# A change to a kernel

A Trainium2 kernel in raw Bass. Each change is traced through the code before it is run; then its result is given, and at the end why.

## The inputs

From the reference program:

~~~python
kernel_name = 'mk_vit_tower_d2_tok_img1024_r4_707bb9'
~~~

The reference program's inputs, by name, type and shape:

~~~text
x: float32 [16, 256, 256, 1]
L0_tok_Wa: float32 [1024, 1]
L0_tok_ba: float32 [1]
L0_tok_Wd1: float32 [3072, 3]
L0_tok_bd1: float32 [3]
L0_tok_Wd2: float32 [12288, 3]
L0_tok_bd2: float32 [3]
L0_tok_Wd3: float32 [49152, 3]
L0_tok_bd3: float32 [3]
L0_attn_Wq: float32 [256, 256]
L0_attn_bq: float32 [256]
L0_attn_Wk: float32 [256, 256]
L0_attn_bk: float32 [256]
L0_attn_Wv: float32 [256, 256]
L0_attn_bv: float32 [256]
L0_ffn_gate_w: float32 [8, 256]
L0_ffn_gate_b: float32 [8]
L0_ffn_w1: float32 [8, 256, 1024]
L0_ffn_b1: float32 [8, 1024]
L0_ffn_w3: float32 [8, 256, 1024]
L0_ffn_b3: float32 [8, 1024]
L0_ffn_w2: float32 [8, 512, 256]
L0_ffn_b2: float32 [8, 256]
L0_ffn_sw1: float32 [256, 1024]
L0_ffn_sb1: float32 [1024]
L0_ffn_sw3: float32 [256, 1024]
L0_ffn_sb3: float32 [1024]
L0_ffn_sw2: float32 [512, 256]
L0_ffn_sb2: float32 [256]
L1_attn_ln1_g: float32 [256]
L1_attn_ln1_b: float32 [256]
L1_attn_ln2_g: float32 [256]
L1_attn_ln2_b: float32 [256]
L1_attn_time_decay: float32 [256]
L1_attn_time_first: float32 [256]
L1_attn_time_mix_k: float32 [256]
L1_attn_time_mix_v: float32 [256]
L1_attn_time_mix_r: float32 [256]
L1_attn_att_Wk: float32 [256, 256]
L1_attn_att_Wv: float32 [256, 256]
L1_attn_att_Wr: float32 [256, 256]
L1_attn_att_Wo: float32 [256, 256]
L1_attn_cm_k: float32 [256]
L1_attn_cm_r: float32 [256]
L1_attn_ffn_Wk: float32 [1024, 256]
L1_attn_ffn_Wr: float32 [256, 256]
L1_attn_ffn_Wv: float32 [256, 1024]
L1_ffn_w_up: float32 [1024, 256]
L1_ffn_w_down: float32 [256, 1024]
~~~

## The kernel

This version passes the check below. Parts that the changes do not touch are left out, as marked.

~~~python
from contextlib import ExitStack
import concourse.bass as bass
from concourse import mybir
F32 = mybir.dt.float32
F32R = mybir.dt.float32r
ALU = mybir.AluOpType
ACT = mybir.ActivationFunctionType
AX = mybir.AxisListType
P = 128
B, S, D = 16, 256, 256
KT = D // P
NT = B * S // P
BT = 4
NB = NT // BT
# ... lines 15 to 19 left out
E, TOPK, I = 8, 2, 512
# ... lines 21 to 24 left out
def ds(start, size):
    return bass.ds(start, size)
# ... lines 27 to 36 left out
class TileStats:
    PER = 2 * BT + 3
# ... lines 39 to 43 left out
    def block(self, dve, rows, mv, i):
        base = self.PER * i
        dve.wait_ge(self.done, base)
        dve.memset(self.tick[:, 0:1], 0.0).then_inc(self.done, 1)
        for t in range(BT):
            dve.bn_stats(self.stats[:, t], rows[:, ds(BT * i + t, 1)]).then_inc(self.done, 1)
        dve.wait_ge(self.done, base + BT + 1)
        dve.memset(self.tick[:, 1:2], 0.0).then_inc(self.done, 1)
        for t in range(BT):
            dve.bn_aggr(self.mean_var[:, t], self.stats[:, t]).then_inc(self.done, 1)
        dve.wait_ge(self.done, base + 2 * BT + 2)
        dve.tensor_scalar(mv[:, ds(BT * i, BT)], self.mean_var[:], 1.0, None, ALU.mult).then_inc(self.done, 1)
    def finish(self, dve):
        dve.wait_ge(self.done, self.PER * NB)
def split_matmuls(pe, out, weights, moving, first=True, last=True):
    n = len(weights)
    for k in range(n):
        (w_hi, w_lo), (m_hi, m_lo) = weights[k], moving[k]
        pe.matmul(out, w_hi, m_hi, start=(first and k == 0), stop=False)
        pe.matmul(out, w_hi, m_lo, start=False, stop=False)
        mm = pe.matmul(out, w_lo, m_hi, start=False, stop=(last and k == n - 1))
    return mm
# ... lines 66 to 73 left out
def wavelet_stage(chip, x, wd, wa, bias, h_rows, slot_x, consts):
# ... lines 75 to 78 left out
    with ExitStack() as ctx:
        def sb(name, shape, dt=F32):
            return ctx.enter_context(nc.sbuf_tensor(name, shape, dt))
# ... lines 82 to 117 left out
        with nc.Block() as block:
# ... lines 119 to 159 left out
            def _(dve):
# ... lines 161 to 168 left out
                for q in range(NQ):
                    dve.wait_ge(s_img[q], 16)
                    for n in range(3):
                        src = img[:, q] if n == 0 else avg[n - 1][:, q]
                        R, C = ROWS[n], COLS[n]
                        rows = src.rearrange("p (r two) c -> p r two c", two=2)
# ... lines 175 to 266 left out
def attention_stage(chip, a):
# ... lines 268 to 270 left out
    Q, K, V = 0, 1, 2
    ORDER = (K, V, Q)
    with ExitStack() as ctx:
        def sb(name, shape, dt=F32):
            return ctx.enter_context(nc.sbuf_tensor(name, shape, dt))
        def ps(name, shape):
            return ctx.enter_context(nc.psum_tensor(name, shape, F32))
# ... lines 278 to 308 left out
        p_j = [[ps(f"p_j{n}{r}", [P, BLK]) for r in range(2)] for n in range(2)]
        p_o = ps("p_o", [P, BT, D])
        p_n = ps("p_n", [P, 512])
        BANK = {K: 0, V: 1, Q: 0}
# ... lines 313 to 321 left out
        s_tr = sem("transposed")
# ... lines 323 to 325 left out
        s_pj = sem("projected")
# ... lines 327 to 344 left out
        s_y = sem("y_ready")
# ... lines 346 to 348 left out
        with nc.Block() as block:
# ... lines 350 to 359 left out
            def _(pe):
# ... lines 361 to 374 left out
                def transposes(i):
                    pe.wait_ge(s_xn, BT * (i + 1))
                    for kt in range(KT):
                        pe.wait_ge(s_lo, KT * i + kt)
                        for t in range(BT):
                            mm = pe.transpose(p_t[:, t * P:(t + 1) * P], xn[:, t, kt * P:(kt + 1) * P], chip.ident[:, :])
                        mm.then_inc(s_tr, 1)
# ... lines 382 to 388 left out
                def back(i):
# ... lines 390 to 414 left out
            def _(act):
                act.wait_ge(s_var, 1)
                act.activation(rstd[:, :], rstd[:, :], ACT.Sqrt).then_inc(s_std, 1)
                def front(i):
                    for kt in range(KT):
                        act.wait_ge(s_tr, KT * i + kt + 1)
                        act.activation(chip.x_block(chip.x_hi, kt, i), p_t[:, :].rearrange("p (b s) -> p b s", b=BI), ACT.Copy).then_inc(s_hi, 1)
                        act.wait_ge(s_nq, i)
                        act.activation(x_full[:, kt], p_t[:, :], ACT.Copy).then_inc(s_xf, 1)
                def back(i):
# ... lines 425 to 461 left out
            def _(dve):
# ... lines 463 to 481 left out
                def front(i):
                    dve.wait_ge(s_tr, KT * i)
                    for t in range(BT):
                        dve.tensor_scalar(xn[:, t:t + 1], chip.h[:, ds(BT * i + t, 1)], chip.mv[:, ds(BT * i + t, 1), 0], rstd[:, ds(BT * i + t, 1)],
                                          ALU.subtract, ALU.mult).then_inc(s_xn, 1)
                    for kt in range(KT):
                        dve.wait_ge(s_hi, KT * i + kt + 1)
                        dve.wait_ge(s_xf, KT * i + kt + 1)
                        dve.tensor_tensor(chip.x_block(chip.x_lo, kt, i), p_t[:, :].rearrange("p (b s) -> p b s", b=BI),
                                          chip.x_block(chip.x_hi, kt, i).bitcast(F32), ALU.subtract).then_inc(s_lo, 1)
                def back(i):
# ... lines 493 to 577 left out
class Routing:
    def __init__(self, nc, ctx):
        def sb(name, shape, dt=F32):
            return ctx.enter_context(nc.sbuf_tensor(name, shape, dt))
# ... lines 582 to 584 left out
def gate_stage(chip, a, route, xn):
    nc = chip.nc
    with ExitStack() as ctx:
        def sb(name, shape, dt=F32):
            return ctx.enter_context(nc.sbuf_tensor(name, shape, dt))
        def ps(name, shape):
            return ctx.enter_context(nc.psum_tensor(name, shape, F32))
# ... lines 592 to 598 left out
        before = sb("before", [P, E, E])
# ... lines 600 to 618 left out
        base = sb("first_block", [P, E])
# ... lines 620 to 636 left out
        s_xa = sem("g_later_set")
        s_tr = sem("g_transposed")
# ... lines 639 to 795 left out
class ExpertBuffers:
    def __init__(self, nc, ctx, tag):
        def sb(name, shape, dt=F32):
            return ctx.enter_context(nc.sbuf_tensor(name + tag, shape, dt))
        def ps(name, shape):
            return ctx.enter_context(nc.psum_tensor(name + tag, shape, F32))
# ... lines 802 to 815 left out
        self.p_y = ps("p_y", [P, BT, D])
# ... lines 817 to 832 left out
def pe_half(pe, u, s, n, j, hf, weights, x, first=False):
# ... lines 834 to 850 left out
def act_inner(act, u, s, n, j, bias):
    for hf in range(2):
# ... lines 853 to 855 left out
        if hf == 0:
            act.wait_ge(s.gm, NJ * n + j + 1)
            act.wait_ge(s.hm, NJ * n + j)
            act.activation(u.sg[:, :], u.g[:, :], ACT.Sigmoid, scale=SWIGLU_ALPHA).then_inc(s.sg, 1)
    act.wait_ge(s.hm, NJ * n + j + 1)
    act.wait_ge(s.w2[j], n)
    act.activation(u.hid_hi[:, j], u.hid[:, j % 2], ACT.Copy).then_inc(s.hh, 1)
# ... lines 863 to 887 left out
def shared_expert_stage(chip, a, route, xn, slot_x):
    nc = chip.nc
    with ExitStack() as ctx:
# ... lines 891 to 897 left out
        with nc.sbuf_tensor("raw_s", [P, KT * 4 * P], F32) as raw, nc.Block() as block:
# ... lines 899 to 910 left out
            def _(act):
                for j, (hi, _, _) in enumerate(chunks):
                    act.wait_ge(s_ld, 32 + 16 * j)
                    act.activation(hi, raw[:, :], ACT.Copy).then_inc(s_hi, 1)
# ... lines 915 to 921 left out
        with nc.Block() as block:
# ... lines 923 to 929 left out
            def _(pe):
                def x(i):
                    return [(chip.x_block(chip.x_hi, k, i), chip.x_block(chip.x_lo, k, i)) for k in range(KT)]
                def body(i, more):
                    for j in range(1, NJ):
                        pe_half(pe, u, s, i, j, 0, NJ, x(i))
                        pe_half(pe, u, s, i, j, 1, NJ, x(i))
                        pe_down(pe, u, s, i, j - 1, 1)
                    if more:
                        pe_half(pe, u, s, i + 1, 0, 0, NJ, x(i + 1))
                    pe_down(pe, u, s, i, NJ - 1, 1)
                    if more:
                        pe_half(pe, u, s, i + 1, 0, 1, NJ, x(i + 1))
# ... lines 943 to 948 left out
            def _(act):
                with act.Fori(0, NB, 1) as i:
# ... lines 951 to 953 left out
            def _(dve):
                with dve.Fori(0, NB, 1) as i:
# ... lines 956 to 958 left out
                    for t in range(BT):
                        h = chip.h[:, ds(BT * i + t, 1)]
                        dve.tensor_tensor(h, h, u.p_y[:, t:t + 1], ALU.add).then_inc(s.out, 1)
def routed_experts_stage(chip, a, route, slot_x, slot_y):
    nc = chip.nc
    with ExitStack() as ctx:
        def sb(name, shape, dt=F32):
            return ctx.enter_context(nc.sbuf_tensor(name, shape, dt))
# ... lines 967 to 983 left out
        s_tr = sem("slots_transposed")
        s_xh = sem("slots_hi_ready")
        s_xl = sem("slots_lo_ready")
        s_y = [sem(f"y_stored{r}") for r in range(2)]
        with nc.Block() as block:
            @block.sync
            def _(sp):
                def expert_of(n):
                    return sp.value_load(route.expert[0:1, ds(n, 1)], min_val=0, max_val=E - 1)
                def load_rows(n, first=False):
                    e = expert_of(n)
                    if not first:
                        sp.wait_ge(s_tr, KT * n)
# ... lines 997 to 1008 left out
                def store(n, parity):
                    sp.wait_ge(s.out, BT * (n + 1))
                    sp.dma_start(slot_y[ds(n * BLK, BLK), :].rearrange("(t p) d -> p t d", p=P), y_out[:, parity]).then_inc(s_y[parity], 16)
# ... lines 1012 to 1015 left out
                with sp.Fori(0, NRB // 2 - 1, 1) as m:
# ... lines 1017 to 1022 left out
                for parity in range(2):
                    sp.wait_ge(s_y[parity], 16 * (NRB // 2))
            @block.gpsimd
            def _(pool):
# ... lines 1027 to 1032 left out
                with pool.Fori(0, NRB, 1) as n:
                    split(n)
            @block.tensor
            def _(pe):
                def x(n):
                    return [(x_hi[:, k, ds(n % 2, 1)], x_lo[:, k, ds(n % 2, 1)]) for k in range(KT)]
                def transposes(n):
                    pe.wait_ge(s_x, 16 * (n + 1))
                    pe.wait_ge(s_xl, KT * n)
                    for kt in range(KT):
                        for t in range(BT):
                            mm = pe.transpose(p_t[kt][:, t * P:(t + 1) * P], x_in[:, t, kt * P:(kt + 1) * P], chip.ident[:, :])
                        mm.then_inc(s_tr, 1)
                def half(n, j, hf, first=False):
                    pe_half(pe, u, s, n, j, hf, NJ * n + j + 1, x(n), first)
                def body(n, more):
                    for j in range(1, NJ):
                        half(n, j, 0)
                        half(n, j, 1)
                        pe_down(pe, u, s, n, j - 1, n + 1)
                        if more and j == 1:
                            transposes(n + 1)
                    if more:
                        pe.wait_ge(s_xl, KT * (n + 2))
                        half(n + 1, 0, 0)
                    pe_down(pe, u, s, n, NJ - 1, n + 1)
                    if more:
                        half(n + 1, 0, 1)
                transposes(0)
                pe.wait_ge(s_xl, KT)
                half(0, 0, 0, first=True)
                half(0, 0, 1, first=True)
                with pe.Fori(0, NRB - 1, 1) as n:
                    body(n, True)
                body(NRB - 1, False)
            @block.scalar
            def _(act):
                def high13(n, j):
                    act.wait_ge(s_r13[j], 16 * (n + 1))
                    act.wait_ge(s.c13, NJ * n)
                    act.activation(u.w13_hi[:, j], w13_raw[:, j], ACT.Copy).then_inc(s_h13, 1)
                def high2(n):
                    act.wait_ge(s_r2, 16 * (n + 1))
                    act.activation(u.w2_hi[:], w2_raw[:], ACT.Copy).then_inc(s_h2, 1)
                def rows(n):
                    for kt in range(KT):
                        act.wait_ge(s_tr, KT * n + kt + 1)
                        act.activation(x_hi[:, kt, ds(n % 2, 1)], p_t[kt][:, :].unsqueeze(1), ACT.Copy).then_inc(s_xh, 1)
                def body(n, more):
                    def bias(j, q):
                        return b13[:, ds(n % 2, 1), 4 * j + q]
                    act.wait_ge(s_b, 16 * (n + 1))
                    for j in range(NJ):
                        act_inner(act, u, s, n, j, bias)
                        if more:
                            high13(n + 1, j)
                            if j == 1:
                                rows(n + 1)
                    act.wait_ge(s.w2[NJ - 1], n + 1)
                    if more:
                        high2(n + 1)
                rows(0)
# ... lines 1095 to 1097 left out
                with act.Fori(0, NRB - 1, 1) as n:
                    body(n, True)
                body(NRB - 1, False)
            @block.vector
            def _(dve):
                def rows(n):
                    for kt in range(KT):
                        dve.wait_ge(s_xh, KT * n + kt + 1)
                        dve.tensor_tensor(x_lo[:, kt, ds(n % 2, 1)], p_t[kt][:, :].unsqueeze(1), x_hi[:, kt, ds(n % 2, 1)].bitcast(F32),
                                          ALU.subtract).then_inc(s_xl, 1)
                def body(n, parity, more):
                    def bias(j, q):
                        return b13[:, ds(n % 2, 1), 4 * j + q]
                    dve.wait_ge(s_b, 16 * (n + 1))
                    for j in range(NJ):
                        dve_inner(dve, u, s, n, j, bias)
                        if more and j == 1:
                            rows(n + 1)
                    dve.wait_ge(s.w2[NJ - 1], n + 1)
                    dve.wait_ge(s_y[parity], 16 * (n // 2) if isinstance(n, int) else 8 * (n - parity))
                    for t in range(BT):
                        dve.tensor_copy(y_out[:, parity, t], u.p_y[:, t]).then_inc(s.out, 1)
                rows(0)
                with dve.Fori(0, NRB // 2 - 1, 1) as m:
                    body(2 * m, 0, True)
                    body(2 * m + 1, 1, True)
                body(NRB - 2, 0, True)
                body(NRB - 1, 1, False)
def combine_stage(chip, route, slot_y):
    nc = chip.nc
    RING = 8
    with ExitStack() as ctx:
        sem = stage_semaphores(nc, ctx)
        rows = ctx.enter_context(nc.sbuf_tensor("expert_rows", [P, RING, TOPK, D], F32))
        s_got = [sem(f"rows_gathered{r}") for r in range(RING)]
        s_add = sem("rows_added")
        with nc.Block() as block:
            @block.gpsimd
            def _(pool):
                for t in range(NT):
                    if t >= RING:
                        pool.wait_ge(s_add, TOPK * (t - RING + 1))
                    for c in range(TOPK):
                        pool.indirect_dma_start(rows[:, t % RING, c], None, slot_y, bass.IndirectOffsetOnAxis(ap=route.slot[:, c, t:t + 1], axis=0)).then_inc(s_got[t % RING], 16)
            @block.vector
            def _(dve):
                for t in range(NT):
                    dve.wait_ge(s_got[t % RING], 16 * TOPK * (t // RING + 1))
                    for c in range(TOPK):
                        if c:
                            dve.wait_ge(s_add, TOPK * t + c)
                        dve.scalar_tensor_tensor(out=chip.h[:, t], in0=rows[:, t % RING, c], scalar=route.weight[:, c, t:t + 1], in1=chip.h[:, t],
                                                 op0=ALU.mult, op1=ALU.add).then_inc(s_add, 1)
                dve.wait_ge(s_add, TOPK * NT)
def ring_block(part, kt, i, first=1):
# ... lines 1153 to 1155 left out
def time_mix_stage(chip, a, x1, mv1):
    nc = chip.nc
    KV = 3
    NO_STATE = -1e38
    with ExitStack() as ctx:
        def sb(name, shape, dt=F32):
            return ctx.enter_context(nc.sbuf_tensor(name, shape, dt))
        def ps(name, shape):
            return ctx.enter_context(nc.psum_tensor(name, shape, F32))
# ... lines 1165 to 1167 left out
        wm_hi = sb("wm_hi", [P, KT, 2, KV, D], F32R)
        wm_lo = sb("wm_lo", [P, KT, 2, KV, D], F32R)
# ... lines 1170 to 1172 left out
        one_m = sb("one_m", [P, KT, KV])
# ... lines 1174 to 1180 left out
        x1_stats = TileStats("x1_stats", sb, sem)
        with nc.sbuf_tensor("wm_raw", [P, KT, KV, D], F32) as w_raw, nc.sbuf_tensor("wo_raw", [P, KT, D], F32) as wo_raw, \
                nc.sbuf_tensor("wm_f", [P, KT, 2, KV, D], F32) as w_f, nc.Block() as block:
            @block.sync
            def _(sp):
                for dst, src in ((vecs[:], a["mix_vecs"].rearrange("(k p) v -> p k v", p=P)),
                                 (w_raw[:], a["w_kvr"].rearrange("(k p) (v o) -> p k v o", p=P, v=KV)),
                                 (wo_raw[:], a["w_o"].rearrange("(k p) o -> p k o", p=P))):
                    sp.dma_start(dst, src).then_inc(s_vec, 16)
# ... lines 1190 to 1196 left out
            def _(dve):
                with dve.Fori(0, NB, 1) as i:
# ... lines 1199 to 1206 left out
                dve.tensor_scalar(one_m[:], vecs[:, :, 0:KV], -1.0, 1.0, ALU.mult, ALU.add).then_inc(s_pd, 1)
# ... lines 1208 to 1210 left out
                for k in range(KT):
                    for v in range(KV):
                        dve.tensor_scalar(w_f[:, k, 0, v], w_raw[:, k, v], vecs[:, k, v:v + 1], None, ALU.mult).then_inc(s_pd, 1)
                        dve.tensor_scalar(w_f[:, k, 1, v], w_raw[:, k, v], one_m[:, k, v:v + 1], None, ALU.mult).then_inc(s_pd, 1)
                dve.wait_ge(s_pd, 6 + 2 * KT * KV)
                dve.tensor_copy(wm_hi[:].rearrange("p k m v d -> p (k m v d)"), w_f[:].rearrange("p k m v d -> p (k m v d)")).then_inc(s_pd, 1)
                dve.tensor_copy(wo_hi[:], wo_raw[:]).then_inc(s_pd, 1)
                dve.wait_ge(s_pd, 6 + 2 * KT * KV + 2)
# ... lines 1219 to 1225 left out
        key, val, gate = pair("key", [P, BLK]), pair("val", [P, BLK]), pair("gate", [P, BLK])
        top = pair("top_state", [P, BI, S + 1])
        keep, add = pair("keep", [P, BLK]), pair("add", [P, BLK])
        mix = pair("mix", [P, 2, BLK])
        addv = pair("addv", [P, BLK])
        num_s, den_s = pair("num_state", [P, BI, S + 1]), pair("den_state", [P, BI, S + 1])
        rw_hi = sb("rw_hi", [P, KT, BLK], F32R)
        rw_lo = sb("rw_lo", [P, KT, BLK], F32R)
# ... lines 1234 to 1240 stand in the diff
        s_xa = sem("xa_ready")
        s_xh = sem("xa_hi_ready")
        s_xl = sem("xa_lo_ready")
        s_pj = sem("kvr_projected")
        s_kv = sem("kvr_kept")
        s_top = sem("top_scanned")
        s_kd = sem("keep_exponent")
# ... lines 1248 to 1256 left out
        s_nd = sem("num_den_chain")
# ... lines 1258 to 1262 left out
        s_rw = sem("rwkv_ready")
        s_rh = sem("rwkv_hi_ready")
        s_rl = sem("rwkv_lo_ready")
        s_y = sem("wo_applied")
        s_xu = sem("x1_updated")
        s_zero = sem("initial_states")
        with nc.Block() as block:
            @block.tensor
# ... lines 1271 to 1320 stand in the diff
                        act.wait_ge(s_ad, KT * i + m + 1)
# ... lines 1322 to 1348 stand in the diff
                    for m in range(KT):
                        pool.wait_ge(s_ae, KT * i + m + 1)
                        pool.tensor_tensor(addv[m][:, :], add[m][:, :], val[m][:, :], ALU.mult).then_inc(s_av, 1)
                    for m in range(KT):
# ... lines 1353 to 1366 stand in the diff
                    dve.memset(top[m][:, :, 0:1], NO_STATE).then_inc(s_zero, 1)
# ... lines 1368 to 1382 stand in the diff
                        before, after = top[m][:, :, 0:S], top[m][:, :, 1:]
                        dve.wait_ge(s_kv, 6 * i + KV * m + 1)
                        for b in range(BI):
                            dve.tensor_tensor_scan(top[m][:, b, 1:], decay[:, m:m + 1].to_broadcast([P, S]), key[m][:, b * S:(b + 1) * S],
                                                   initial=NO_STATE, op0=ALU.add, op1=ALU.max).then_inc(s_top, 1)
                        dve.wait_ge(s_top, BI * (two + m + 1))
                        dve.scalar_tensor_tensor(out=by_image(keep[m][:, :]), in0=before, scalar=decay[:, m:m + 1], in1=after,
                                                 op0=ALU.add, op1=ALU.subtract).then_inc(s_kd, 1)
                        dve.scalar_tensor_tensor(out=by_image(mix[m][:, 1]), in0=by_image(key[m][:, :]), scalar=u, in1=before,
                                                 op0=ALU.add, op1=ALU.subtract).then_inc(s_ch, 1)
                        dve.wait_ge(s_ch, 2 * (two + m) + 1)
# ... lines 1394 to 1399 stand in the diff
                        for b in range(BI):
                            dve.tensor_tensor_scan(den_s[m][:, b, 1:], keep[m][:, b * S:(b + 1) * S], add[m][:, b * S:(b + 1) * S],
                                                   initial=0.0, op0=ALU.mult, op1=ALU.add).then_inc(s_sc, 1)
                        dve.wait_ge(s_av, two + m + 1)
# ... lines 1404 to 1420 stand in the diff
                        base = 2 * (two + m)
                        dve.wait_ge(s_y0, two + m + 1)
                        dve.wait_ge(s_dn, two + m + 1)
                        dve.tensor_tensor(mix[m][:, 0], mix[m][:, 0], key[m][:, :], ALU.mult).then_inc(s_nw, 1)
                        dve.wait_ge(s_nw, base + 1)
                        dve.scalar_tensor_tensor(out=mix[m][:, 0], in0=mix[m][:, 0], scalar=2.0, in1=key[m][:, :], op0=ALU.subtract, op1=ALU.mult).then_inc(s_nw, 1)
# ... lines 1427 to 1443 stand in the diff
    NH = 4 * D // P
    with ExitStack() as ctx:
        def sb(name, shape, dt=F32):
            return ctx.enter_context(nc.sbuf_tensor(name, shape, dt))
        def ps(name, shape):
            return ctx.enter_context(nc.psum_tensor(name, shape, F32))
# ... lines 1450 to 1463 left out
        with nc.sbuf_tensor("wk_raw", [P, KT, NH * P], F32) as wk_raw, nc.sbuf_tensor("wv_raw", [P, NH, D], F32) as wv_raw, \
                nc.sbuf_tensor("wr_raw", [P, KT, D], F32) as wr_raw, nc.Block() as block:
            @block.sync
            def _(sp):
                for dst, src in ((vecs[:], a["cm_vecs"].rearrange("(k p) v -> p k v", p=P)),
# ... lines 1469 to 1471 left out
                    sp.dma_start(dst, src).then_inc(s_vec, 16)
            @block.scalar
            def _(act):
# ... lines 1475 to 1477 left out
                act.activation(wk_hi[:], wk_raw[:], ACT.Copy).then_inc(s_pa, 1)
                act.activation(wv_hi[:], wv_raw[:], ACT.Copy).then_inc(s_pa, 1)
                act.activation(wr_hi[:], wr_raw[:], ACT.Copy).then_inc(s_pa, 1)
            @block.vector
            def _(dve):
                dve.tensor_scalar(rstd[:, :], mv1[:, :, 1], LN_EPS, None, ALU.add).then_inc(s_pd, 1)
# ... lines 1484 to 1502 left out
        gate = sb("gate2", [P, BT, D])
# ... lines 1504 to 1506 left out
        p_y = ps("p_y2", [P, BT, D])
        p_r = ps("p_r2", [P, BT, D])
        s_xn = sem("xn2_ready")
        s_tr = sem("transposed2")
# ... lines 1511 to 1514 left out
        s_xl = sem("x2_lo_ready")
# ... lines 1516 to 1526 left out
        with nc.Block() as block:
            @block.tensor
            def _(pe):
                def transposes(i):
                    pe.wait_ge(s_xn, BT * (i + 1))
                    for kt in range(KT):
                        for t in range(BT):
                            mm = pe.transpose(p_t[kt][:, t * P:(t + 1) * P], xn[:, t, kt * P:(kt + 1) * P], chip.ident[:, :])
                        mm.then_inc(s_tr, 1)
                def up(i, j, first):
                    if j >= 2 or not first:
                        pe.wait_ge(s_po, NH * i + j - 1)
                    if j == 0:
                        pe.wait_ge(s_xl, 2 * KT * (i + 1))
                    split_matmuls(pe, p_u[j % 2][:, :], [(wk_hi[:, k, j * P:(j + 1) * P], wk_lo[:, k, j * P:(j + 1) * P]) for k in range(KT)],
                                  [(xk_hi[:, k, ds(i % 2, 1)], xk_lo[:, k, ds(i % 2, 1)]) for k in range(KT)]).then_inc(s_up, 1)
                def down(i, j, first=False):
# ... lines 1544 to 1546 left out
                    for t in range(BT):
                        hi, lo = hid_hi[:, j, t * P:(t + 1) * P], hid_lo[:, j, t * P:(t + 1) * P]
                        pe.matmul(p_y[:, t], hi, wv_hi[:, j], start=(j == 0 and t % 2 == 0), stop=False, skip_group_check=True)
                        pe.matmul(p_y[:, t], hi, wv_lo[:, j], start=False, stop=False, skip_group_check=True)
                        mm = pe.matmul(p_y[:, t], lo, wv_hi[:, j], start=False, stop=(j == NH - 1), skip_group_check=True)
                    mm.then_inc(s_dn[j], 1)
                def gates(i, first):
                    if not first:
                        pe.wait_ge(s_g, 2 * i)
                    for t in range(BT):
                        mm = split_matmuls(pe, p_r[:, t], [(xr_hi[:, k, t * P:(t + 1) * P], xr_lo[:, k, t * P:(t + 1) * P]) for k in range(KT)],
# ... lines 1558 to 1560 left out
                def body(i, first=False, last=False):
                    for j in range(NH):
                        up(i, j, first)
                        if j >= 2:
                            down(i, j - 2, first)
                        elif not first:
                            down(i - 1, NH + j - 2)
                        if j == 1:
                            gates(i, first)
                        if j == 4 and not last:
                            transposes(i + 1)
                transposes(0)
                body(0, first=True)
                with pe.Fori(1, NB - 1, 1) as i:
                    body(i)
                body(NB - 1, last=True)
# ... lines 1577 to 1579 left out
            def _(act):
                def rows(i, first=False):
                    if not first:
                        act.wait_ge(s_mx, 2 * KT * i)
                    for kt in range(KT):
                        act.wait_ge(s_tr, KT * i + kt + 1)
                        act.activation(xc[:, kt, :, 1:1 + S], by_image(p_t[kt][:, :]), ACT.Identity, bias=vecs[:, kt, 3:4], scale=vecs[:, kt, 2:3]).then_inc(s_xc, 1)
                    act.wait_ge(s_xc, KT * (i + 1))
                    for kt in range(KT):
                        for v in range(2):
                            act.activation(by_image(old[:, v, kt]), xc[:, kt, :, 0:S], ACT.Copy, scale=one_m[:, kt, v:v + 1]).then_inc(s_old, 1)
                def high_parts(i, first=False):
                    if not first:
                        act.wait_ge(s_r, 2 * i)
                    for kt in range(KT):
                        for v in range(2):
                            act.wait_ge(s_mx, 2 * KT * i + 2 * kt + v + 1)
                            dst = xk_hi[:, kt, ds(i % 2, 1)] if v == 0 else xr_hi[:, kt:kt + 1]
                            act.activation(dst, mixed[:, v, kt:kt + 1], ACT.Copy).then_inc(s_xh, 1)
                def gates(i, first):
                    if not first:
                        act.wait_ge(s_h, BT * i)
                    for n in range(2):
                        act.wait_ge(s_r, 2 * i + n + 1)
                        act.activation(gate[:, 2 * n:2 * n + 2], p_r[:, 2 * n:2 * n + 2], ACT.Sigmoid).then_inc(s_g, 1)
                def high(i, j, first=False):
# ... lines 1606 to 1608 left out
                    act.activation(hid_hi[:, j], sqr[:, j % 2], ACT.Copy).then_inc(s_hh, 1)
                def body(i, first=False, last=False):
                    for j in range(NH):
# ... lines 1612 to 1617 left out
                        elif not first:
# ... lines 1619 to 1621 left out
                        if not last:
                            if j == 4:
                                rows(i + 1)
                            if j == 5:
                                high_parts(i + 1)
                rows(0, first=True)
                high_parts(0, first=True)
                body(0, first=True)
                with act.Fori(1, NB - 1, 1) as i:
                    body(i)
                body(NB - 1, last=True)
                high(NB - 1, NH - 1)
            @block.gpsimd
            def _(pool):
                with pool.Fori(0, NB, 1) as i:
                    for kt in range(KT):
                        for v in range(2):
                            pool.wait_ge(s_xh, 2 * KT * i + 2 * kt + v + 1)
                            hi = xk_hi[:, kt, ds(i % 2, 1)] if v == 0 else xr_hi[:, kt:kt + 1]
                            dst = xk_lo[:, kt, ds(i % 2, 1)] if v == 0 else xr_lo[:, kt:kt + 1]
                            pool.tensor_tensor(dst, mixed[:, v, kt:kt + 1], hi.bitcast(F32), ALU.subtract).then_inc(s_xl, 1)
                    for t in range(BT):
                        tile = ds(BT * i + t, 1)
                        pool.tensor_tensor(chip.h[:, tile], chip.h[:, tile], x1[:, tile], ALU.add).then_inc(s_hx, 1)
            @block.vector
            def _(dve):
                def rows(i, first=False):
                    if not first:
                        dve.wait_ge(s_tr, KT * i)
                    for t in range(BT):
                        tile = ds(BT * i + t, 1)
                        dve.tensor_scalar(xn[:, t:t + 1], x1[:, tile], mv1[:, tile, 0], rstd[:, tile], ALU.subtract, ALU.mult).then_inc(s_xn, 1)
                def mixes(i, first=False):
                    if not first:
                        dve.wait_ge(s_xl, 2 * KT * i)
# ... lines 1657 to 1664 left out
                def results(i):
                    dve.wait_ge(s_g, 2 * (i + 1))
                    dve.wait_ge(s_dn[NH - 1], i + 1)
                    for t in range(BT):
                        dve.tensor_tensor(gate[:, t], gate[:, t], p_y[:, t], ALU.mult).then_inc(s_ry, 1)
                    dve.wait_ge(s_hx, BT * (i + 1))
                    for t in range(BT):
                        h = chip.h[:, ds(BT * i + t, 1)]
                        dve.wait_ge(s_ry, BT * i + t + 1)
                        dve.tensor_tensor(h, h, gate[:, t:t + 1], ALU.add).then_inc(s_h, 1)
# ... lines 1675 to 1677 left out
                def body(i, first=False, last=False):
                    for j in range(NH):
# ... lines 1680 to 1685 left out
                        elif not first:
                            low(i - 1, NH - 1)
                        if j == 1 and not first:
                            results(i - 1)
                        if j == 2 and not last:
                            rows(i + 1)
# ... lines 1692 to 1695 left out
                rows(0, first=True)
                mixes(0, first=True)
                body(0, first=True)
                with dve.Fori(1, NB - 1, 1) as i:
                    body(i)
                body(NB - 1, last=True)
                low(NB - 1, NH - 1)
                results(NB - 1)
                statistics(NB - 1)
                stats.finish(dve)
def ternary_stage(chip, a, out):
# ... lines 1707 to 1709 left out
    with ExitStack() as ctx:
        def sb(name, shape, dt=F32):
            return ctx.enter_context(nc.sbuf_tensor(name, shape, dt))
        def ps(name, shape):
            return ctx.enter_context(nc.psum_tensor(name, shape, F32))
# ... lines 1715 to 1726 left out
        with nc.sbuf_tensor("up_raw", [P, KT, NH * P], F32) as up_raw, nc.sbuf_tensor("down_raw", [P, NH, D], F32) as down_raw, \
                nc.sbuf_tensor("above", [P, KT * NH * P], F32) as above, nc.sbuf_tensor("below", [P, KT * NH * P], F32) as below, \
                nc.sbuf_tensor("abs_sum", [P, 2], F32) as abs_sum, nc.sbuf_tensor("limits", [P, 2, 2], F32) as limits, \
                nc.psum_tensor("total", [P, 2], F32) as total, nc.Block() as block:
            @block.sync
            def _(sp):
                for dst, src in ((up_raw[:], a["w_up"].rearrange("(k p) o -> p k o", p=P)),
                                 (down_raw[:], a["w_down"].rearrange("(k p) o -> p k o", p=P)), (ones[:], a["ones"])):
                    sp.dma_start(dst, src).then_inc(s_ld, 16)
# ... lines 1736 to 1744 left out
            def _(dve):
# ... lines 1746 to 1760 left out
                for k, (raw, dst) in enumerate(((up_raw, w_up), (down_raw, w_down))):
# ... lines 1762 to 1766 left out
                    dve.tensor_tensor(dst[:].rearrange("p a b -> p (a b)"), above[:, :], below[:, :], ALU.subtract).then_inc(s_pd, 1)
# ... lines 1768 to 1776 left out
        p_y = ps("p_y3", [P, BT, D])
        p_s = ps("p_s3", [P, BT])
        s_xn = sem("xn3_ready")
        s_tr = sem("transposed3")
        s_xh = sem("x3_hi_ready")
        s_xl = sem("x3_lo_ready")
# ... lines 1783 to 1793 left out
        with nc.Block() as block:
# ... lines 1795 to 1801 left out
            def _(pe):
                def transposes(i):
                    pe.wait_ge(s_xn, BT * (i + 1))
                    pe.wait_ge(s_xl, KT * i)
                    for kt in range(KT):
                        for t in range(BT):
                            mm = pe.transpose(p_t[kt][:, t * P:(t + 1) * P], xn[:, t, kt * P:(kt + 1) * P], chip.ident[:, :])
                        mm.then_inc(s_tr, 1)
# ... lines 1810 to 1831 left out
                def back(i):
                    pe.wait_ge(s_xl, KT * (i + 1))
                    up(i, 0)
                    for j in range(1, NH):
                        up(i, j)
                        down(i, j - 1)
                    down(i, NH - 1)
# ... lines 1839 to 1844 left out
            def _(act):
                def front(i):
                    for kt in range(KT):
                        act.wait_ge(s_tr, KT * i + kt + 1)
                        act.activation(ring_block(x_hi, kt, i), by_image(p_t[kt][:, :]), ACT.Copy).then_inc(s_xh, 1)
                def back(i):
                    def high(j):
                        act.wait_ge(s_ge, NH * i + j + 1)
                        act.wait_ge(s_dn[j], i)
                        act.activation(hid_hi[:, j], act_out[:, j % 2], ACT.Copy).then_inc(s_hh, 1)
                    for j in range(NH):
                        act.wait_ge(s_up, NH * i + j + 1)
                        act.wait_ge(s_hl, NH * i + max(j - 1, 0))
                        act.wait_ge(s_sq, NH * i + max(j - 1, 0))
                        act.activation(act_out[:, j % 2], p_u[j % 2][:, :], ACT.Gelu).then_inc(s_ge, 1)
                        high(j)
                    act.wait_ge(s_ss, NH * (i + 1))
                    act.wait_ge(s_h, BT * i)
                    act.activation(rms[:, :], p_s[:, :], ACT.Sqrt, scale=1.0 / (NH * P)).then_inc(s_rt, 1)
# ... lines 1864 to 1876 left out
            def _(dve):
                def front(i):
                    dve.wait_ge(s_tr, KT * i)
                    for t in range(BT):
                        tile = ds(BT * i + t, 1)
                        dve.tensor_scalar(xn[:, t:t + 1], chip.h[:, tile], chip.mv[:, tile, 0], scale[:, tile], ALU.subtract, ALU.mult).then_inc(s_xn, 1)
                    for kt in range(KT):
                        dve.wait_ge(s_xh, KT * i + kt + 1)
                        dve.tensor_tensor(ring_block(x_lo, kt, i), by_image(p_t[kt][:, :]), ring_block(x_hi, kt, i).bitcast(F32), ALU.subtract).then_inc(s_xl, 1)
                def back(i):
# ... lines 1887 to 1904 left out
def build_program(nc, a, out, scratch, stop=9, start=0):
    with ExitStack() as ctx:
        chip = Chip(nc, ctx)
        route = Routing(nc, ctx)
        with nc.sbuf_tensor("x_hi", [P, KT, B, XS], F32R) as chip.x_hi, nc.sbuf_tensor("x_lo", [P, KT, B, XS], F32R) as chip.x_lo:
# ... lines 1910 to 1912 left out
            if stop > 1:
                with nc.sbuf_tensor("xn_rows", [P, NT, D], F32) as xn:
# ... lines 1915 to 1919 left out
        if stop > 2:
            with nc.sbuf_tensor("x1", [P, NT, D], F32) as x1, nc.sbuf_tensor("mv1", [P, NT, 2], F32) as mv1:
# ... lines 1922 to 1937 left out
    for name, w, rows, cols in (("wd_fine", f["L0_tok_Wd3"], 4, 128), ("wd_mid", f["L0_tok_Wd2"], 2, 64), ("wd_coarse", f["L0_tok_Wd1"], 1, 32)):
# ... lines 1939 to 2001 left out
~~~

## The check

Each version is built for the chip and then run in the instruction-level simulator with its race detector on. The run must end, and the outputs must be finite and agree with the reference within bounds. A version can fail by a data race, a semaphore race, a deadlock, NaN or inf, wrong values, a read of memory that it has not written, or a refusal by the build. The simulator fills memory that was never written with NaN and refuses most reads of bytes that still belong to an earlier tile.

## Change 1, to the kernel above

~~~diff
--- before.py
+++ after.py
@@ -1234,7 +1234,6 @@
         p_t = [ps(f"p_t1_{k}", [P, BLK]) for k in range(KT)]
         p_j = [ps(f"p_j1_{k}", [P, BLK]) for k in range(4)]
         p_y = ps("p_y1", [P, BT, D])
-        BANK = [0, 1, 2, 3, 0, 1]
         s_x1 = sem("x1_ready")
         s_xn = sem("xn1_ready")
         s_tr = sem("transposed1")
@@ -1271,50 +1270,67 @@
             def _(pe):
                 def transposes(i):
                     pe.wait_ge(s_xn, BT * (i + 1))
-                    pe.wait_ge(s_xa, KT * i)
                     for kt in range(KT):
                         for t in range(BT):
                             mm = pe.transpose(p_t[kt][:, t * P:(t + 1) * P], xn[:, t, kt * P:(kt + 1) * P], chip.ident[:, :])
                         mm.then_inc(s_tr, 1)
-                def back(i):
+                def projections(i, first=False):
                     pe.wait_ge(s_xl, KT * (i + 1))
                     for n in range(2 * KV):
                         m, v = n // KV, n % KV
-                        pe.wait_ge(s_kv, 6 * i + max(n - 3, 0))
+                        if n >= 4 or not first:
+                            pe.wait_ge(s_kv, 6 * i + n - 3)
                         w, x = [], []
                         for k in range(KT):
                             for shifted in range(2):
                                 w.append((wm_hi[:, k, shifted, v, m * P:(m + 1) * P], wm_lo[:, k, shifted, v, m * P:(m + 1) * P]))
                                 x.append((ring_block(x_hi, k, i, 1 - shifted), ring_block(x_lo, k, i, 1 - shifted)))
-                        split_matmuls(pe, p_j[BANK[n]][:, :], w, x).then_inc(s_pj, 1)
+                        split_matmuls(pe, p_j[n % 4][:, :], w, x).then_inc(s_pj, 1)
+                def outputs(i, first=False):
                     pe.wait_ge(s_rl, KT * (i + 1))
-                    pe.wait_ge(s_xu, BT * i)
+                    if not first:
+                        pe.wait_ge(s_xu, BT * i)
                     for t in range(BT):
                         split_matmuls(pe, p_y[:, t], [(rw_hi[:, k, t * P:(t + 1) * P], rw_lo[:, k, t * P:(t + 1) * P]) for k in range(KT)],
                                       [(wo_hi[:, k], wo_lo[:, k]) for k in range(KT)]).then_inc(s_y, 1)
+                def body(i, first=False, ahead=2):
+                    if ahead >= 1:
+                        projections(i + 1)
+                    if ahead >= 2:
+                        transposes(i + 2)
+                    outputs(i, first)
                 transposes(0)
-                with pe.Fori(0, NB - 1, 1) as i:
-                    transposes(i + 1)
-                    back(i)
-                back(NB - 1)
+                transposes(1)
+                projections(0, first=True)
+                body(0, first=True)
+                with pe.Fori(1, NB - 2, 1) as i:
+                    body(i)
+                body(NB - 2, ahead=1)
+                body(NB - 1, ahead=0)
             @block.scalar
             def _(act):
-                def front(i):
-                    act.wait_ge(s_xl, KT * i)
+                def rows(i):
+                    if not isinstance(i, int) or i > 0:
+                        act.wait_ge(s_xl, KT * i)
+                    if not isinstance(i, int) or i > 1:
+                        act.wait_ge(s_pj, 6 * (i - 1))
                     for kt in range(KT):
                         act.wait_ge(s_tr, KT * i + kt + 1)
                         act.activation(xa[:, kt], p_t[kt][:, :], ACT.Identity, bias=vecs[:, kt, 4:5], scale=vecs[:, kt, 3:4]).then_inc(s_xa, 1)
                     for kt in range(KT):
                         act.wait_ge(s_xa, KT * i + kt + 1)
                         act.activation(ring_block(x_hi, kt, i), by_image(xa[:, kt]), ACT.Copy).then_inc(s_xh, 1)
-                def back(i):
-                    act.wait_ge(s_rw, KT * i)
+                def body(i, first=False, ahead=2):
+                    if not first:
+                        act.wait_ge(s_rw, KT * i)
                     for m in range(KT):
                         for v, dst in enumerate((key[m], val[m])):
-                            act.wait_ge(s_pj, 6 * i + KV * m + v + 1)
-                            act.activation(dst[:, :], p_j[BANK[KV * m + v]][:, :], ACT.Copy).then_inc(s_kv, 1)
-                        act.wait_ge(s_pj, 6 * i + KV * m + 3)
-                        act.activation(gate[m][:, :], p_j[BANK[KV * m + 2]][:, :], ACT.Sigmoid).then_inc(s_kv, 1)
+                            n = KV * m + v
+                            act.wait_ge(s_pj, 6 * i + n + 1)
+                            act.activation(dst[:, :], p_j[n % 4][:, :], ACT.Copy).then_inc(s_kv, 1)
+                        n = KV * m + 2
+                        act.wait_ge(s_pj, 6 * i + n + 1)
+                        act.activation(gate[m][:, :], p_j[n % 4][:, :], ACT.Sigmoid).then_inc(s_kv, 1)
                     for m in range(KT):
                         act.wait_ge(s_kd, KT * i + m + 1)
                         act.activation(keep[m][:, :], keep[m][:, :], ACT.Exp).then_inc(s_ke, 1)
@@ -1322,27 +1338,33 @@
                         act.activation(add[m][:, :], add[m][:, :], ACT.Exp).then_inc(s_ae, 1)
                         act.wait_ge(s_md, KT * i + m + 1)
                         act.activation(mix[m][:], mix[m][:], ACT.Exp).then_inc(s_me, 1)
+                    if ahead >= 2:
+                        rows(i + 2)
                     for m in range(KT):
                         act.wait_ge(s_dn, KT * i + m + 1)
                         act.activation(key[m][:, :], mix[m][:, 0], ACT.Ln).then_inc(s_ln, 1)
+                    for m in range(KT):
                         act.wait_ge(s_ln, KT * i + m + 1)
                         act.activation(key[m][:, :], key[m][:, :], ACT.Exp, scale=-1.0).then_inc(s_y0, 1)
+                    if not first:
+                        act.wait_ge(s_y, BT * i)
                     for m in range(KT):
                         act.wait_ge(s_rw, KT * i + m + 1)
-                        act.wait_ge(s_y, BT * i)
                         act.activation(rw_hi[:, m], addv[m][:, :], ACT.Copy).then_inc(s_rh, 1)
-                front(0)
-                with act.Fori(0, NB - 1, 1) as i:
-                    front(i + 1)
-                    back(i)
-                back(NB - 1)
+                rows(0)
+                rows(1)
+                body(0, first=True)
+                with act.Fori(1, NB - 2, 1) as i:
+                    body(i)
+                body(NB - 2, ahead=1)
+                body(NB - 1, ahead=0)
             @block.gpsimd
             def _(pool):
-                def front(i):
+                def rows(i):
                     for kt in range(KT):
                         pool.wait_ge(s_xh, KT * i + kt + 1)
                         pool.tensor_tensor(ring_block(x_lo, kt, i), by_image(xa[:, kt]), ring_block(x_hi, kt, i).bitcast(F32), ALU.subtract).then_inc(s_xl, 1)
-                def back(i):
+                def body(i, ahead=2):
                     for m in range(KT):
                         pool.wait_ge(s_top, BI * (KT * i + m + 1))
                         pool.tensor_tensor(by_image(add[m][:, :]), by_image(key[m][:, :]), top[m][:, :, 1:], ALU.subtract).then_inc(s_ad, 1)
@@ -1353,14 +1375,17 @@
                         pool.wait_ge(s_me, KT * i + m + 1)
                         pool.wait_ge(s_av, KT * i + m + 1)
                         pool.tensor_tensor(val[m][:, :], mix[m][:, 1], val[m][:, :], ALU.mult).then_inc(s_n2, 1)
+                    if ahead >= 2:
+                        rows(i + 2)
                     for m in range(KT):
                         pool.wait_ge(s_rh, KT * i + m + 1)
                         pool.tensor_tensor(rw_lo[:, m], addv[m][:, :], rw_hi[:, m].bitcast(F32), ALU.subtract).then_inc(s_rl, 1)
-                front(0)
-                with pool.Fori(0, NB - 1, 1) as i:
-                    front(i + 1)
-                    back(i)
-                back(NB - 1)
+                rows(0)
+                rows(1)
+                with pool.Fori(0, NB - 2, 1) as i:
+                    body(i)
+                body(NB - 2, ahead=1)
+                body(NB - 1, ahead=0)
             @block.vector
             def _(dve):
                 for m in range(KT):
@@ -1368,15 +1393,23 @@
                     dve.memset(num_s[m][:, :, 0:1], 0.0).then_inc(s_zero, 1)
                     dve.memset(den_s[m][:, :, 0:1], 0.0).then_inc(s_zero, 1)
                 dve.wait_ge(s_zero, 3 * KT)
-                def front(i):
-                    dve.wait_ge(s_tr, KT * i)
+                def rows(i, first=False):
+                    if not first:
+                        dve.wait_ge(s_tr, KT * i)
                     for t in range(BT):
                         tile = ds(BT * i + t, 1)
                         dve.tensor_scalar(xn[:, t:t + 1], chip.h[:, tile], chip.mv[:, tile, 0], rstd[:, 1, tile], ALU.subtract, ALU.mult).then_inc(s_xn, 1)
                     for t in range(BT):
                         tile = ds(BT * i + t, 1)
                         dve.tensor_scalar(x1[:, tile], chip.h[:, tile], chip.mv[:, tile, 0], rstd[:, 0, tile], ALU.subtract, ALU.mult).then_inc(s_x1, 1)
-                def back(i):
+                def results(i):
+                    for t in range(BT):
+                        tile = ds(BT * i + t, 1)
+                        dve.wait_ge(s_y, BT * i + t // 2 * 2 + 2)
+                        dve.tensor_tensor(x1[:, tile], x1[:, tile], p_y[:, t:t + 1], ALU.add).then_inc(s_xu, 1)
+                    dve.wait_ge(s_xu, BT * (i + 1))
+                    x1_stats.block(dve, x1, mv1, i)
+                def body(i, first=False, ahead=2):
                     two = KT * i
                     for m in range(KT):
                         u = vecs[:, m, 6:7]
@@ -1394,6 +1427,8 @@
                         dve.tensor_scalar(mix[m][:, 0], mix[m][:, 1], 0.0, -1.0, ALU.max, ALU.mult).then_inc(s_ch, 1)
                         dve.wait_ge(s_ch, 2 * (two + m) + 2)
                         dve.tensor_scalar(mix[m][:, 1], mix[m][:, 1], 0.0, None, ALU.min).then_inc(s_md, 1)
+                    if not first:
+                        results(i - 1)
                     for m in range(KT):
                         dve.wait_ge(s_ke, two + m + 1)
                         dve.wait_ge(s_ae, two + m + 1)
@@ -1404,17 +1439,19 @@
                         for b in range(BI):
                             dve.tensor_tensor_scan(num_s[m][:, b, 1:], keep[m][:, b * S:(b + 1) * S], addv[m][:, b * S:(b + 1) * S],
                                                    initial=0.0, op0=ALU.mult, op1=ALU.add).then_inc(s_sc, 1)
+                    if ahead >= 2:
+                        rows(i + 2)
                     for m in range(KT):
-                        base = 3 * (two + m)
                         dve.wait_ge(s_me, two + m + 1)
                         dve.wait_ge(s_sc, 2 * BI * (two + m + 1))
                         dve.tensor_tensor(by_image(addv[m][:, :]), by_image(mix[m][:, 0]), num_s[m][:, :, 0:S], ALU.mult).then_inc(s_nd, 1)
                         dve.tensor_tensor(by_image(mix[m][:, 0]), by_image(mix[m][:, 0]), den_s[m][:, :, 0:S], ALU.mult).then_inc(s_nd, 1)
-                        dve.wait_ge(s_nd, base + 2)
+                        dve.wait_ge(s_nd, 3 * two + 2 * m + 2)
                         dve.tensor_tensor(mix[m][:, 0], mix[m][:, 0], mix[m][:, 1], ALU.add).then_inc(s_dn, 1)
+                    for m in range(KT):
                         dve.wait_ge(s_n2, two + m + 1)
                         dve.tensor_tensor(addv[m][:, :], addv[m][:, :], val[m][:, :], ALU.add).then_inc(s_nd, 1)
-                        dve.wait_ge(s_nd, base + 3)
+                        dve.wait_ge(s_nd, 3 * two + 2 * KT + m + 1)
                         dve.wait_ge(s_kv, 6 * i + KV * m + 3)
                         dve.tensor_tensor(addv[m][:, :], addv[m][:, :], gate[m][:, :], ALU.mult).then_inc(s_q, 1)
                     for m in range(KT):
@@ -1427,17 +1464,14 @@
                         dve.wait_ge(s_nw, base + 2)
                         dve.wait_ge(s_q, two + m + 1)
                         dve.scalar_tensor_tensor(out=addv[m][:, :], in0=addv[m][:, :], scalar=-1.0, in1=mix[m][:, 0], op0=ALU.mult, op1=ALU.mult).then_inc(s_rw, 1)
-                    for t in range(BT):
-                        tile = ds(BT * i + t, 1)
-                        dve.wait_ge(s_y, BT * i + t // 2 * 2 + 2)
-                        dve.tensor_tensor(x1[:, tile], x1[:, tile], p_y[:, t:t + 1], ALU.add).then_inc(s_xu, 1)
-                    dve.wait_ge(s_xu, BT * (i + 1))
-                    x1_stats.block(dve, x1, mv1, i)
-                front(0)
-                with dve.Fori(0, NB - 1, 1) as i:
-                    front(i + 1)
-                    back(i)
-                back(NB - 1)
+                rows(0, first=True)
+                rows(1)
+                body(0, first=True)
+                with dve.Fori(1, NB - 2, 1) as i:
+                    body(i)
+                body(NB - 2, ahead=1)
+                body(NB - 1, ahead=0)
+                results(NB - 1)
                 x1_stats.finish(dve)
 def channel_mix_stage(chip, a, x1, mv1):
     nc = chip.nc
~~~

### Trace

1. Hunks in order, from the constants: BLK is 512 (p_t slices of BT*P), BI=2, KT=2, KV=3, NB = 16*256/128/4 = 8.
   - Declarations: `BANK = [0,1,2,3,0,1]` goes; `p_j[n % 4]` gives the same map.
   - PE: `transposes` loses `pe.wait_ge(s_xa, KT * i)`. `back` splits into `projections` (s_xl, s_kv, s_pj, p_j) and `outputs` (s_rl, s_xu, s_y, p_y). The s_kv wait becomes `6 * i + n - 3`. The order is transposes(0), transposes(1), projections(0), then body(i) = projections(i+1), transposes(i+2), outputs(i).
   - ACT: `rows(i)` writes xa and x_hi from p_t, waits on s_xl and s_pj, and `rows(i + 2)` stands inside body(i) before the Ln. The Ln/Exp loop is split; the s_y wait is hoisted.
   - Pool: rows(i+2) stands before the rw_lo work.
   - DVE: rows(i+2) is mid body, `results(i - 1)` is deferred into body(i), the s_nd counts change, and results(NB-1) comes at the end.

2. DVE chain counts. s_nd gets 3*KT = 6 increments a block. Block 0: the first loop issues two for each m and waits `3 * two + 2 * m + 2` = 2, then 4. The second loop adds one each and waits `3 * two + 2 * KT + m + 1` = 5, then 6. Block 3 (two=6): 20, 22, 23, 24, after 18 earlier increments. Block 7 (two=14): 44, 46, 47, 48. The counts match.

3. xn and xa at the start. DVE rows(0) writes xn (s_xn=4) and x1. rows(1) waits `s_tr >= KT * i` = 2, so transposes(0) has finished reading xn before it is overwritten. ACT rows(1) waits s_xl>=2, so Pool has read xa of block 0. Both buffers are covered.

4. p_t at the start. Does anything hold transposes(1) until ACT has read block 0 from p_t?
   PE: transposes(0) waits s_xn>=4, writes p_t[0] and p_t[1], and brings s_tr to 2. transposes(1) now waits only `pe.wait_ge(s_xn, BT * (i + 1))`, that is s_xn>=8, and then writes the same p_t[0][:, 0:128].
   ACT rows(0): `act.wait_ge(s_tr, KT * i + kt + 1)` (1, then 2), then `act.activation(xa[:, kt], p_t[kt][:, :], ...)`, then s_xa +1.
   s_xn reaches 8 through DVE rows(1), whose only cross-engine wait is s_tr>=2. That is PE's own completion and includes nothing from ACT. The printed DVE code before it (memsets, s_zero, rows(0)) waits on nothing from ACT in this block either.
   The old code made transposes(1) wait s_xa>=2, exactly these two reads. With that wait gone, there is no path from ACT's read of p_t[kt] for block 0 to PE's write for block 1.

5. Does the same removal matter later? transposes(2) follows projections(1), which waits `s_xl >= KT * 2` = 4. Pool reaches 4 after s_xh>=4. Each block 1 x_hi activation waits s_xa>=3 or 4, and those increments are attached to the p_t reads. So from block 2 onwards p_t is closed through s_xl. Only transposes(1) is exposed.

6. Could timing hide step 4? After s_tr=2, DVE still has four tensor_scalar ops over 256 fp32 elements. ACT has two 512-element activations with pointer bias and scale. The Trainium skill's ScalarE page gives about 280 + 0.833N ns for a pointer bias plus about 93 ns for another pointer operand, so roughly 800 ns each, besides a possible table load. The two streams are close in time. The skill's PSUM page says that a TensorE write and a ScalarE read of one bank and quadrant at once are a collision and are not arbitrated. Timing gives no happens-before edge in any case, and the detector looks for that edge.

7. p_j banks across a block boundary. projections(1), n=0 waits s_kv >= 6+0-3 = 3 and writes p_j[0]. The last user of p_j[0] is n=4 of block 0, which ACT reads for its 5th s_kv increment. n=1 waits 4 and writes p_j[1], whose previous reader (n=5) gives increment 6. n=2 (wait 5, previous reader 3) and n=3 (wait 6, previous reader 4) are safe. Does the s_xl>=4 wait close n=0? Pool rows(1) depends on ACT rows(1), which precedes ACT body(0), so it does not cover those reads. PE issues projections(1) directly after projections(0), so p_j[0] can be overwritten before ACT's copy of n=4. This is a second data race. The old wait of 6*i at n=0 covered it.

8. Does the new order also stall? projections(1), n=4 waits s_kv >= 6+4-3 = 7. The seventh increment is the first key copy of ACT body(1). Before that, ACT must finish body(0), whose `rows(i + 2)` is rows(2) and waits s_tr >= 5. The fifth s_tr increment comes from transposes(2), which PE issues after projections(1). PE waits for ACT body(1), and ACT waits for PE transposes(2): a cycle. n=0 to 3 need at most 6 and pass. So the run also stops for ever in the first body, later than the accesses of steps 4 and 7.

9. Remaining places.
   - ring: ACT rows(2) waits s_pj>=6, so projections(0) has read block 0; the slot arithmetic of `ring_block` is left out.
   - p_y: outputs(i) waits s_xu>=4*i, which results(i-1) in DVE body(i) supplies; that comes before the rw data of block i, so it closes.
   - rw_hi: the hoisted `s_y >= BT * i` still precedes the writes.
   - Ln then Exp: each Exp waits s_ln>=KT*i+m+1 and closes.
   - x1: rows(i+2) and results(i-1) touch different tiles, and `x1_stats.block` runs in order of i.

10. Ranking. The missing order between ACT's block 0 reads of p_t and PE's transposes(1) is met first, in the preamble, and exists on every schedule. The p_j[0] and p_j[1] reuse follows at projections(1). The cycle of step 8 is met only at n=4 of that same call. A race detector that stops at the first unordered pair would report the p_t access; only if it let both races by would the hang be the result. The forecast is a data race, with deadlock as the alternative.

Verdict before the run: it fails with a data race (chance of passing: 2 in 100).

### Result

The version failed with a data race.

~~~text
PsumBankConflict: PSUM bank conflict (core 0): PE WRITE(p_t1_0) and the earlier Activation READ(p_t1_0) both use PSUM bank 0, partitions 0-31, and nothing orders them: the earlier instruction is Activation instruction #845 and engine PE is only synchronized with Activation instructions through #844.
Prior Instruction I-5375 : ACT Activation wait:S[transposed1]>=1 out=[dt.float32@xa_set:[[1024, 128], [1, 512]]] in=[dt.float32@p_t1_0_set:[[512, 128], [1, 512]], dt.float32@vecs_set+4:[[16, 128], [1, 1]], dt.float32@vecs_set+3:[[16, 128], [1, 1]], 0] func=ActivationFunctionType.Identity  update:S[xa_ready]++1
Current Instruction I-4862 :  PE Matmult wait:S[xn1_ready]>=8 out=[dt.float32@p_t1_0_set:[[512, 128], [1, 128]]] in=[dt.float32@ident_set:[[128, 128], [1, 128]], dt.float32@xn1_set:[[1024, 128], [1, 128]]] start_tensor_calc=True stop_tensor_calc=True is_transpose=True tile_size=(128, 128) tile_position=(0, 0) 
~~~

## Trying a fix

Step 4 found it: the PE write at `s_xn >= 8` is transposes(1), and Activation #845 is ACT's block 0 read of `p_t1_0`. The `s_xa` wait must return; steps 7 and 8 also need the `p_j` reuse counts and the PE order mended.

~~~diff
--- before.py
+++ after.py
@@ -1271,4 +1271,5 @@
                 def transposes(i):
                     pe.wait_ge(s_xn, BT * (i + 1))
+                    pe.wait_ge(s_xa, KT * i)
                     for kt in range(KT):
                         for t in range(BT):
@@ -1280,5 +1281,5 @@
                         m, v = n // KV, n % KV
                         if n >= 4 or not first:
-                            pe.wait_ge(s_kv, 6 * i + n - 3)
+                            pe.wait_ge(s_kv, 6 * i + max(n - 3, 0))
                         w, x = [], []
                         for k in range(KT):
@@ -1295,8 +1296,8 @@
                                       [(wo_hi[:, k], wo_lo[:, k]) for k in range(KT)]).then_inc(s_y, 1)
                 def body(i, first=False, ahead=2):
+                    if ahead >= 2:
+                        transposes(i + 2)
                     if ahead >= 1:
                         projections(i + 1)
-                    if ahead >= 2:
-                        transposes(i + 2)
                     outputs(i, first)
                 transposes(0)
~~~

`s_xa` orders both `p_t` reads before the next transposes. Waiting for 6*i before n=0 to 3 covers the block i-1 readers of all four `p_j` banks. With transposes(i+2) first, ACT can finish body(i) and reach the copies that projections(i+1) needs at n=4 and 5, while projections still precede outputs(i). The remaining risk is the ring arithmetic, which is not printed, or a deferred result; the traced waits close without a cycle. Chance of passing: 86 in 100.

The patched version passed the check.

The run confirms that the patched order builds, ends and agrees with the reference; the patched version was not run on a chip. The patch cures the fault. The wait for 6*i is more than n=0, 2 and 3 need, since their last readers count 6*i - 1, 6*i - 3 and 6*i - 2. It gives up starting `projections(i + 1)` before `transposes(i + 2)`. Issuing `transposes(i + 2)` between n=3 and n=4 would also open the cycle. No run tested the three hunks separately.

## Why change 1 failed

The message's rule decides the case: when two engines share a PSUM bank and partitions, something must order their accesses. The passing kernel held these transposes by `pe.wait_ge(s_xa, KT * i)`, whose increments are attached to the two activations that read `p_t`. The Trainium skill's PSUM page agrees for the chip: a TensorE write and a ScalarE read that overlap on one bank and quadrant are not arbitrated and give an error and wrong data. A chip is therefore exposed too; whether the two overlap in time is not run.

The trace in hindsight. Step 4 decided it. The results show only which fault is met first: no run showed the races of step 7 or the cycle of step 8 by themselves. Recounted from the code, both were there, and the patched version has neither. Its `projections(1)` waits s_kv 6 at n=0 to 3, then 7 and 8, and stands behind `transposes(2)`, so ACT can leave `body(0)`. Step 6 rested on estimated timing. Step 9 left the slots of `ring_block` open because its lines are left out.

To carry over. When a software-pipelining change drops a wait that guards a reused buffer, check the prologue's back-to-back calls separately: in the steady loop another wait (here s_xl in `projections`) may cover the reader, while the second prologue call may have no such cover.
